# A change to a kernel

A Trainium2 kernel in raw Bass for eight cores. Each change is traced through the code before it is run; then its result is given, and at the end why.

## The inputs

From the reference program:

~~~python
kernel_name = 'mk_sandwich_d1_jaxref_r8_811da1'
~~~

The reference program's inputs, by name, type and shape, before any split over the cores:

~~~text
L0_attn_x: float32 [4, 1024, 128]
L0_attn_w_attn: float32 [384, 128]
L0_attn_b_attn: float32 [384]
L0_attn_w_proj: float32 [128, 128]
L0_attn_b_proj: float32 [128]
L0_attn_w_assign: float32 [64, 128]
L0_ffn_ln1_g: float32 [128]
L0_ffn_ln1_b: float32 [128]
L0_ffn_w_qkv: float32 [128, 384]
L0_ffn_b_qkv: float32 [384]
L0_ffn_w_o: float32 [128, 128]
L0_ffn_b_o: float32 [128]
L0_ffn_ln2_g: float32 [128]
L0_ffn_ln2_b: float32 [128]
L0_ffn_gate_w: float32 [128, 8]
L0_ffn_gate_b: float32 [8]
L0_ffn_W1: float32 [8, 128, 512]
L0_ffn_b1: float32 [8, 512]
L0_ffn_W2: float32 [8, 512, 128]
L0_ffn_b2: float32 [8, 128]
~~~

## The kernel

This version passes the check below. Parts that the changes do not touch are left out, as marked.

~~~python
import concourse.bass as bass
from concourse import mybir
from contextlib import ExitStack
P = 128
B, T, C = 4, 1024, 128
CORES = 8
OWN = B * T // CORES
H, D = 16, 8
HG, J = 4, 4
NT, NOWN = T // P, OWN // P
NCL, GS = 64, 32
NTPC = T // NCL
NCPG = GS // NTPC
NG = T // GS
E, DFF = 8, 512
FC = DFF // P
TK = T + NCL
PARTS = 3
PAIRS = [(1, 3), (1, 2), (1, 1), (2, 1), (3, 1), (2, 2)]
ROWS = len(PAIRS) * D
KROWS = ROWS + PARTS
MASK0 = 64
HW = 32
SCALE = float(D) ** -0.5
EPS = 1e-5
NEG = -1e30
fp32 = mybir.dt.float32
bf16 = mybir.dt.bfloat16
ALU = mybir.AluOpType
ACT = mybir.ActivationFunctionType
AX = mybir.AxisListType
def over(ap, n, axis=1):
    a = ap.unsqueeze(axis)
    s = list(a.shape)
    s[axis] = n
    return a.broadcast_to(s)
class Chain:
    def __init__(self, eng, sem):
        self.eng, self.sem, self.n = eng, sem, 0
# ... lines 40 to 45 left out
def program(nc, A, out):
    ctx = ExitStack()
    v = Buffers()
    with ctx:
        def sb(name, shape, dt=fp32):
            return ctx.enter_context(nc.sbuf_tensor(name, shape, dt))
        v.sem = lambda name: ctx.enter_context(nc.semaphore(name))
        dram = lambda name, shape: nc.dram_tensor(name, shape, bf16, kind="Internal").ap()
        v.q_dram = [dram(f"q_parts{s}", [H * D, len(PAIRS), n]) for s, n in ((1, T), (2, OWN))]
        v.k_dram = [dram(f"k_parts{s}", [H * D, len(PAIRS), n]) for s, n in ((1, TK), (2, T))]
        v.ps = ctx.enter_context(nc.psum_tensor("ps", [P, 8, 512], fp32))
        v.ident, v.identb = sb("ident", [P, P]), sb("identb", [P, P], bf16)
        v.X = sb("X", [P, NT, C])
        v.XN = sb("XN", [P, NT, C])
        v.Z = sb("Z", [P, NOWN, C])
        v.hT = sb("hT", [P, T])
        v.Qst = [sb(f"Qst{g}", [P, T // 512, J, 512], bf16) for g in range(HG)]
        v.Q2 = [q[:, 0, :, :].rearrange("p j n -> p (j n)").rearrange("p (h j n) -> p h j n", h=2, j=J) for q in v.Qst]
        v.Kst = [sb(f"Kst{g}", [P, J, TK], bf16) for g in range(HG)]
        v.Vst = sb("Vst", [P, NT, H, HW])
        v.Vcl = sb("Vcl", [P, H // 2, 2 * HW])
        work = sb("work", [P, 2 * (T + TK) + PARTS * (T + TK) // 2])
        place = [0]
# ... lines 69 to 75 left out
        v.ring = [carve(512) for _ in range(8)]
        v.Osb = [carve(512) for _ in range(2)]
        v.rec = carve(4 * J)
# ... lines 79 to 95 left out
        v.sm, v.wT, v.sm2 = sb("sm", [NT, P]), sb("wT", [NT, P]), sb("sm2", [NT, 2, E])
        v.Aw, v.cxT = sb("Aw", [P, NT, P]), sb("cxT", [P, P])
        v.Mneg, v.Mres = ([sb(f"{n}{i}", [P, J * 4]) for i in range(2)] for n in ("Mneg", "Mres"))
        v.Mpart = [sb(f"Mpart{i}", [P, PARTS * J * 4], bf16) for i in range(2)]
        v.MT = [sb(f"MT{i}", [PARTS * J * 4, P], bf16) for i in range(2)]
        v.was = sb("was", [P, NT, C])
        v.Y = v.was
        v.GL, v.red = sb("GL", [P, 6, NOWN, E]), sb("red", [P, 7, NOWN])
        v.EW = sb("EW", [P, NOWN, E])
        v.late = v.sem("late_loaded")
        v.experts_in = v.sem("experts_loaded")
        v.stacked = [[v.sem(f"stack{stage}_{g}_loaded") for g in range(HG)] for stage in (1, 2)]
        v.n_stacked = [0, 0]
        v.kc_stored = v.sem("clusters_parts_stored")
        v.stored = [v.sem(f"parts{stage}_stored") for stage in (1, 2)]
        prepare1(nc, A, v)
        attend(nc, 1, A, v)
        prepare2(nc, v)
        attend(nc, 2, A, v)
        route(nc, v)
        experts(nc, v, out)
def row_stats(dve, chain, v, src, n):
    for t in range(n):
        last = dve.bn_stats(v.stat[:, t, :], src(t))
    chain(last)
    for t in range(n):
        last = dve.bn_aggr(v.mv[:, t, :], v.stat[:, t, :])
# ... lines 123 to 125 left out
def prepare1(nc, A, v):
    S = {n: v.sem(f"p1_{n}") for n in (
# ... lines 128 to 137 left out
    v.n_stacked[0] = 16 * (3 + 2 + 1 + 1)
    Q, KL, KC = v.QF[:, :], v.KF[:, 0:T], v.KF[:, T:TK]
    with nc.Block() as block:
        @block.sync
        def _(sp):
            for n in range(2):
                sp.dma_start(v.X[:, n * 4:n * 4 + 4, :],
                             A["x"].rearrange("(t p) c -> p t c", p=P)[:, n * 4:n * 4 + 4, :]).then_inc(S[f"x{n}"], 16)
            for dst, src in early[0::2]:
                sp.dma_start(dst, src).then_inc(S["early"], 16)
            for g in range(2):
                constant_rows(sp, A, v, g)
            store_all(sp, qd, kd[:, :, 0:T], v, S, v.stored[0], T, T)
        @block.scalar
        def _(act):
            for dst, src in first:
                act.dma_start(dst, src).then_inc(S["first"], 16)
            for dst, src in early[1::2]:
                act.dma_start(dst, src).then_inc(S["early"], 16)
            act.wait_ge(S["aggr"], 1)
            act.activation(v.small[:, 0, :], v.mv[:, :, 1], ACT.Sqrt, bias=v.eps[:, 0:1]).then_inc(S["root"], 1)
            act.activation(v.small[:, 7, 0:1], v.eps[:, 0:1], ACT.Exp)
            act.wait_ge(S["turned"], 1)
            act.activation(v.hT[:, 0:512], v.ps[:, 0, :], ACT.Copy).then_inc(S["hT"], 1)
            act.wait_ge(S["turned"], 2)
            act.activation(v.hT[:, 512:T], v.ps[:, 1, :], ACT.Copy).then_inc(S["hT"], 1)
            act.wait_ge(S["shifted"], 1)
            act.activation(v.wT[:, :], v.sm[:, :], ACT.Exp).then_inc(S["ex"], 1)
            act.wait_ge(S["qf"], 1)
            act.activation(v.Qp[:, 0, :], Q, ACT.Copy).then_inc(S["q1"], 1)
            act.wait_ge(S["kf"], 1)
            act.activation(v.Kp[:, 0, 0:T], KL, ACT.Copy).then_inc(S["k1"], 1)
            act.wait_ge(S["qr"], 1)
            act.activation(v.Qp[:, 1, :], v.QR[:, :], ACT.Copy).then_inc(S["q2"], 1)
            act.wait_ge(S["kr"], 1)
            act.activation(v.Kp[:, 1, 0:T], v.KR[:, 0:T], ACT.Copy).then_inc(S["k2"], 1)
            act.wait_ge(S["cx_ps"], 1)
            act.activation(v.cxT[:, :], v.ps[:, 1, 0:P], ACT.Copy).then_inc(S["cx"], 1)
            for a in range(PARTS):
                act.wait_ge(S["kc1"], a + 1)
                store_part(act, kd[:, :, T:TK], 1, a, v.Kp[:, a, T:TK]).then_inc(v.kc_stored, 16)
        @block.gpsimd
        def _(pool):
            chain = Chain(pool, S["const"])
            chain(pool.memset(v.Vst[:, :, :, D:HW], 0.0))
            chain(pool.memset(v.Vcl[:, :, :], 0.0))
            chain(pool.memset(v.Vst[:, :, :, D:D + 1], 1.0))
            chain(pool.memset(v.Vcl[0:64, :, D:D + 1], 1.0))
            chain(pool.memset(v.Vcl[64:P, :, HW + D:HW + D + 1], 1.0))
            pool.wait_ge(S["q2"], 1)
            pool.tensor_tensor(v.Qp[:, 2, :], v.QR[:, :], v.Qp[:, 1, :], ALU.subtract).then_inc(S["q3"], 1)
# ... lines 189 to 294 left out
    at = [i for i, pair in enumerate(PAIRS) if pair[side] == a + 1]
    step = at[1] - at[0] if len(at) > 1 else 1
    return eng.dma_start(dram[:, at[0]:at[-1] + 1:step, :], over(src, len(at)))
def head_rows(dram, g):
    return dram[g * J * D:(g + 1) * J * D].rearrange("(j d) i n -> (d i) j n", j=J)
# ... lines 300 to 305 left out
def constant_rows(sp, A, v, g):
    qm, km = A["c_qrows"].bitcast(bf16), A["c_krows"].bitcast(bf16)
    for h in range(2):
        sp.dma_start(v.Qst[g][ROWS:P, h, :, :], over(qm[:, h * 512:h * 512 + 512], J)).then_inc(v.stacked[0][g], 16)
    sp.dma_start(v.Kst[g][ROWS:P, :, :], over(km, J)).then_inc(v.stacked[0][g], 16)
def late_loads(A, v):
    return [(v.bvrow[:, 1, :], A["b_v2"].partition_broadcast(P)), (v.w2[:, :], A["w_qkv2"]),
            (v.wp[:, :], A["w_proj"]), (v.wo[:, :], A["w_o"]),
            (v.bprow[:, :], A["b_proj"].partition_broadcast(P)), (v.borow[:, :], A["b_o"].partition_broadcast(P)),
            (v.gw[:, :], A["gate_w"]),
            (v.gbrow[:, :], A["gate_b"].partition_broadcast(P)), (v.iota[:, :], A["c_iota"]),
            (v.b1T[:, :, :], A["b1T"]), (v.b2b[:, :, :].rearrange("p e c -> p (e c)"), A["b2"].partition_broadcast(P))]
def expert_loads(A, v):
    return [(v.W1[:, :, :], A["W1"].rearrange("e p f -> p e f")),
            (v.W2[:, :, :, :].rearrange("p e f c -> p (e f) c"), A["W2"].rearrange("e (f p) c -> p (e f) c", p=P))]
def attend(nc, stage, A, v):
    S = {n: v.sem(f"a{stage}_{n}") for n in (
        "s1_full", "s1_free", "chain", "split", "turn", "mt", "rows0", "rows1", "s2_full", "exp", "av", "osb",
        "over", "normed")}
    full = stage == 2
    UNITS = 2 * HG
    QU = (OWN if full else T) // 2
    TILES = QU // P
    M = J * TILES
    PIECES = M if full else TILES
    CHUNKS = NT * J * QU // 512 if full else 2 + TILES
    START = PIECES + 3 if full else PIECES + 4
    LEAD = PIECES + 7 if full else 2 * PIECES + 2
    SPACED = (0, 1, 1, 2)
    TURN_AFTER, LAST_TURN_AFTER = (3, 3) if full else (2, 1)
    OVER_AFTER = 2 if full else 1
    LAG, GROUP = (8, 2) if full else (3, 1)
    RING = len(v.ring)
    SLOTS = 2
    place = lambda u: (u // 2, u % 2)
    queries = [v.Q2[g] if full else v.Qst[g] for g in range(HG)]
    def order():
        steps, waiting, due = [], [], []
        pieces = 0
        def look_ahead(want, c=0):
            nonlocal pieces
            while pieces < min(want, UNITS * PIECES):
                steps.append(("piece", pieces // PIECES, pieces % PIECES))
                pieces += 1
                if pieces == PIECES:
                    steps.append(("turn", 0, 0))
                elif pieces % PIECES == TURN_AFTER and pieces > 2 * PIECES:
                    steps.append(("turn", pieces // PIECES - 1, 0))
                if pieces == UNITS * PIECES:
                    due.append((c + LAST_TURN_AFTER, "turn", UNITS - 1, 0))
        def values(n):
            for w in waiting[:n]:
                steps.append(("av", *w))
                if w[1] == CHUNKS - 1:
                    steps.append(("copy", w[0], 0))
                    due.append((w[0] * CHUNKS + w[1] + LAG + OVER_AFTER, "over", w[0], 0))
            del waiting[:n]
        look_ahead(START)
        for c in range(UNITS * CHUNKS):
            steps.append(("chunk", c // CHUNKS, c % CHUNKS))
            waiting.append((c // CHUNKS, c % CHUNKS))
            look_ahead(LEAD + (c // 4 * 2 + SPACED[c % 4] if full else (c + 1) * PIECES // CHUNKS), c)
            if len(waiting) >= LAG:
                values(GROUP)
            for event in sorted(due):
                if event[0] <= c:
                    due.remove(event)
                    steps.append(event[1:])
        values(len(waiting))
        steps.extend(event[1:] for event in sorted(due))
        return steps
    STEPS = order()
    late, heavy = late_loads(A, v), expert_loads(A, v)
    v.n_late = 16 * len(late)
    with nc.Block() as block:
        @block.sync
        def _(sp):
            def load(g):
                for h in range(2):
                    half = head_rows(v.q_dram[stage - 1], g)[:, :, h * QU:h * QU + QU]
                    sp.dma_start(queries[g][0:ROWS, h, :, :], half).then_inc(v.stacked[stage - 1][g], 16)
                sp.dma_start(v.Kst[g][0:ROWS, :, 0:T], head_rows(v.k_dram[stage - 1][:, :, 0:T], g))\
                  .then_inc(v.stacked[stage - 1][g], 16)
                if not full:
                    sp.wait_ge(v.kc_stored, 16 * PARTS)
                    sp.dma_start(v.Kst[g][0:ROWS, :, T:TK], head_rows(v.k_dram[0][:, :, T:TK], g))\
                      .then_inc(v.stacked[0][g], 16)
            sp.wait_ge(v.stored[stage - 1], 16 * 2 * PARTS)
            for g in range(2):
                load(g)
            for u in range(UNITS):
                g, h = place(u)
                sp.wait_ge(S["mt"], u + 1)
                sp.dma_start(queries[g][ROWS:KROWS, h, :, :].rearrange("p j (t q) -> p (j t) q", q=P),
                             v.MT[u % SLOTS][0:PARTS * M, :]).then_inc(S[f"rows{u % SLOTS}"], 16)
                if u < HG - 2:
                    if not full:
                        constant_rows(sp, A, v, u + 2)
                    load(u + 2)
                if not full and u == SLOTS:
                    for dst, src in late:
                        sp.dma_start(dst, src).then_inc(v.late, 16)
                if full and u in (3, 5):
                    sp.dma_start(*heavy[u // 2 - 1]).then_inc(v.experts_in, 16)
            for s in range(SLOTS):
                sp.wait_ge(S[f"rows{s}"], 16 * (UNITS // SLOTS))
        def spare_bank(pe, turned, overs):
            for sem, n in (("mt", turned), ("normed", overs)):
                if n:
                    pe.wait_ge(S[sem], n)
        @block.tensor
        def _(pe):
            n1 = n2 = turned = overs = 0
            for kind, u, k in STEPS:
                g, h = place(u)
                Q, K = queries[g][:, h, :, :], v.Kst[g]
                if kind == "piece":
                    if k == 0:
                        pe.wait_ge(v.stacked[stage - 1][g], v.n_stacked[stage - 1])
                    if n1 >= 2:
                        pe.wait_ge(S["s1_free"], n1 - 1)
                    banks = v.ps[:, n1 % 2 * 2:n1 % 2 * 2 + 2, :]
                    if full:
                        t, j = k // J, k % J
                        for n in range(2):
                            last = pe.matmul(banks[:, n, :], Q[:, j, t * P:t * P + P],
                                             K[:, j, n * 512:n * 512 + 512], start=True, stop=True)
                    else:
                        q0, k0 = k * P, h * 512 + k * P
                        for j in range(J):
                            at = j % 2 * (P + NCL)
                            pe.matmul(banks[:, j // 2, at:at + P], Q[:, j, q0:q0 + P], K[:, j, k0:k0 + P],
                                      start=True, stop=True)
                            last = pe.matmul(banks[:, j // 2, at + P:at + P + NCL], Q[:, j, q0:q0 + P],
                                             K[:, j, T:TK], start=True, stop=True)
                    last.then_inc(S["s1_full"], 1)
                    n1 += 1
                elif kind == "turn":
                    pe.wait_ge(S["split"], u + 1)
                    spare_bank(pe, turned, overs)
                    pe.transpose(v.ps[0:PARTS * M, 7, 0:P // 2].bitcast(bf16), v.Mpart[u % SLOTS][:, 0:PARTS * M],
                                 v.identb[:, :])\
                      .then_inc(S["turn"], 1)
                    turned += 1
                elif kind == "chunk":
                    if k == 0:
                        pe.wait_ge(S[f"rows{u % SLOTS}"], 16 * (u // SLOTS + 1))
                    if n2 >= 2:
                        pe.wait_ge(S["exp"], n2 - 1)
                    o = v.ps[:, 4 + n2 % 2, :]
                    if full:
                        kt, j = k // 2, k % 2 * 2
                        for i in range(2):
                            last = pe.matmul(o[:, i * QU:i * QU + QU], K[:, j + i, kt * P:kt * P + P], Q[:, j + i, :],
                                             start=True, stop=True)
                    elif k < 2:
                        for i in range(2):
                            last = pe.matmul(o[64 * i:64 * i + 64, :], K[:, 2 * k + i, T:TK],
                                             Q[:, 2 * k + i, :], start=True, stop=True)
                    else:
                        q0, k0 = (k - 2) * P, h * 512 + (k - 2) * P
                        for j in range(J):
                            last = pe.matmul(o[:, j * P:j * P + P], K[:, j, k0:k0 + P], Q[:, j, q0:q0 + P],
                                             start=True, stop=True)
                    last.then_inc(S["s2_full"], 1)
                    n2 += 1
                elif kind == "av":
                    n = u * CHUNKS + k
                    pe.wait_ge(S["exp"], n + 1)
                    if k == 0 and u >= 1:
                        pe.wait_ge(S["osb"], u)
                    p = v.ring[n % RING]
                    if full:
                        kt = k // 2
                        for i in range(2):
                            j = k % 2 * 2 + i
                            last = pe.matmul(v.ps[HW * j:HW * j + HW, 6, 0:QU], v.Vst[:, kt, g * J + j, :],
                                             p[:, i * QU:i * QU + QU], start=kt == 0, stop=kt == NT - 1)
                    elif k < 2:
                        last = pe.matmul(v.ps[64 * k:64 * k + 64, 6, :], v.Vcl[:, g * 2 + k, :], p[:, :],
                                         start=True, stop=False, skip_group_check=True)
                    else:
# ... lines 488 to 501 left out
        def _(dve):
            chain = Chain(dve, S["chain"])
            n1 = 0
            for kind, u, k in STEPS:
                s = u % SLOTS
                if kind == "piece":
                    if k == 0 and u >= SLOTS:
                        dve.wait_ge(S["turn"], u - SLOTS + 1)
                    dve.wait_ge(S["s1_full"], n1 + 1)
                    banks = v.ps[:, n1 % 2 * 2:n1 % 2 * 2 + 2, :]
                    if full:
                        t, j = k // J, k % J
                        at = j * TILES + t
                        ins = dve.tensor_reduce(v.Mneg[s][:, at:at + 1], banks.rearrange("p a n -> p (a n)"),
                                                AX.X, ALU.max, negate=True)
                    else:
                        ins = dve.tensor_reduce(v.Mneg[s][:, :].rearrange("p (j t) -> p j t", j=J)[:, :, k],
                                                banks[:, :, 0:2 * (P + NCL)].rearrange("p a (j n) -> p a j n", j=2),
                                                AX.X, ALU.max, negate=True)
                    ins.then_inc(S["s1_free"], 1)
                    n1 += 1
                    if k == PIECES - 1:
                        m, r = v.Mneg[s][:, 0:M], v.Mres[s][:, 0:M]
                        part = [v.Mpart[s][:, a * M:a * M + M] for a in range(PARTS)]
                        dve.wait_ge(S["s1_free"], n1)
                        chain(dve.tensor_copy(part[0], m))
                        chain(dve.tensor_tensor(r, m, part[0], ALU.subtract))
                        chain(dve.tensor_copy(part[1], r))
                        dve.tensor_tensor(part[2], r, part[1], ALU.subtract).then_inc(S["split"], 1)
                elif kind == "turn":
                    if u >= SLOTS:
                        dve.wait_ge(S[f"rows{s}"], 16 * (u // SLOTS))
                    dve.wait_ge(S["turn"], u + 1)
                    dve.tensor_copy(v.MT[s][0:PARTS * M, :], v.ps[0:PARTS * M, 7, 0:P // 2].bitcast(bf16))\
                       .then_inc(S["mt"], 1)
                elif kind == "over":
                    g, h = place(u)
                    dve.wait_ge(S["over"], u + 1)
                    heads = v.ps[:, 7, 0:QU].rearrange("p (t j r) -> p t j r", t=TILES, j=J)
                    chain(dve.reciprocal(v.rec[:, 0:M], v.ps[:, 7, 0:QU].rearrange("p (n r) -> p n r", r=HW)[:, :, D]))
                    att = v.XN[:, h * TILES:h * TILES + TILES, g * J * D:(g + 1) * J * D]
                    dve.tensor_tensor(att.rearrange("p t (j d) -> p t j d", j=J), heads[:, :, :, 0:D],
                                      over(v.rec[:, 0:M].rearrange("p (t j) -> p t j", j=J), D, 3), ALU.mult)\
                       .then_inc(S["normed"], 1)
        @block.scalar
        def _(act):
            n = 0
            for kind, u, k in STEPS:
                if kind == "chunk":
                    act.wait_ge(S["s2_full"], n + 1)
                    if n >= RING:
                        act.wait_ge(S["av"], n - RING + 1)
                    act.activation(v.ring[n % RING][:, :], v.ps[:, 4 + n % 2, :], ACT.Exp, scale=SCALE)\
                       .then_inc(S["exp"], 1)
                    n += 1
                elif kind == "copy":
                    act.wait_ge(S["av"], (u + 1) * CHUNKS)
                    if u >= 2:
                        act.wait_ge(S["over"], u - 1)
                    act.activation(v.Osb[u % 2][:, 0:QU], v.ps[:, 6, 0:QU], ACT.Copy).then_inc(S["osb"], 1)
def project(pe, v, t, w):
    return pe.matmul(v.ps[:, t, 0:C], v.hT[:, t * P:t * P + P], w[:, :], start=True, stop=True)
def prepare2(nc, v):
    S = {n: v.sem(f"p2_{n}") for n in (
        "att_turned", "att0", "att1", "y_ps", "y", "z", "chain", "aggr", "root", "norm", "norm_s", "turned", "hT", "hTv",
        "q_ps", "k_ps", "v_ps", "qf", "kf", "q1", "k1",
        "qr", "kr", "q2", "k2", "q3", "k3", "const")}
    qd, kd = v.q_dram[1], v.k_dram[1]
    v.n_stacked[1] = 16 * 3
    Q, QR, K, KR = v.QF[:, 0:OWN], v.QR[:, 0:OWN], v.KF[:, 0:T], v.KR[:, 0:T]
    std, rstd, rz, vz, r2, rr, shift = (v.small[:, k, :] for k in range(7))
    col = lambda k: v.cols[:, k:k + 1]
    with nc.Block() as block:
        @block.tensor
        def _(pe):
            pe.wait_ge(v.late, v.n_late)
            for n in range(2):
                for t in range(n * 4, n * 4 + 4):
# ... lines 580 to 603 left out
        def _(act):
            act.wait_ge(S["att_turned"], 1)
            act.activation(v.hT[:, 0:512], v.ps[:, 6, :], ACT.Copy).then_inc(S["att0"], 1)
            for n, src in ((1, v.mv[:, :, 1]), (2, v.mv[:, :, 1]), (3, vz)):
                act.wait_ge(S["aggr"], n)
                act.activation(std, src, ACT.Sqrt, bias=v.eps[:, 0:1]).then_inc(S["root"], 1)
            act.wait_ge(S["aggr"], 4)
            for t in range(4, NT):
                act.activation(v.XN[:, t, :], v.X[:, t, :], ACT.Identity, bias=shift[:, t:t + 1], scale=rr[:, t:t + 1])\
                   .then_inc(S["norm_s"], 1)
            act.wait_ge(S["turned"], 1)
            act.activation(v.hT[:, 0:512], v.ps[:, 2, :], ACT.Identity, bias=col(v.B1), scale=col(v.G1))\
               .then_inc(S["hT"], 1)
            act.wait_ge(S["qf"], 1)
            act.activation(v.Qp[:, 0, 0:OWN], Q, ACT.Copy).then_inc(S["q1"], 1)
            act.wait_ge(S["kf"], 1)
            act.activation(v.Kp[:, 0, 0:T], K, ACT.Copy).then_inc(S["k1"], 1)
            act.wait_ge(S["qr"], 1)
            act.activation(v.Qp[:, 1, 0:OWN], QR, ACT.Copy).then_inc(S["q2"], 1)
            act.wait_ge(S["kr"], 1)
            act.activation(v.Kp[:, 1, 0:T], KR, ACT.Copy).then_inc(S["k2"], 1)
        @block.gpsimd
        def _(pool):
            chain = Chain(pool, S["const"])
            for g in range(HG):
                chain(pool.memset(v.Qst[g][:, 0, :, :].bitcast(fp32), 0.0))
            pool.wait_ge(S["q2"], 1)
            pool.tensor_tensor(v.Qp[:, 2, 0:OWN], QR, v.Qp[:, 1, 0:OWN], ALU.subtract).then_inc(S["q3"], 1)
            pool.wait_ge(S["z"], NOWN)
            pool.wait_ge(v.late, v.n_late)
            pool.tensor_tensor(v.Z[:, :, :], v.Z[:, :, :], over(v.borow[:, :], NOWN), ALU.add)
        @block.vector
# ... lines 636 to 693 left out
        def _(sp):
            store_all(sp, qd, kd, v, S, v.stored[1], OWN, T)
def route(nc, v):
    S = {n: v.sem(f"r_{n}") for n in (
# ... lines 698 to 702 left out
        def _(pe):
            for t in range(NOWN):
                last = pe.transpose(v.ps[:, 4, t * C:t * C + C], v.XN[:, t, :], v.ident[:, :])
            last.then_inc(S["att_turned"], 1)
            pe.wait_ge(S["att"], 1)
            for t in range(NOWN):
                project(pe, v, t, v.wo).then_inc(S["y_ps"], 1)
            for t in range(NOWN):
                pe.wait_ge(S["norm"], t + 1)
                last = pe.transpose(v.ps[:, 5, t * C:t * C + C], v.XN[:, t, :], v.ident[:, :])
            last.then_inc(S["turned"], 1)
        @block.scalar
        def _(act):
            act.wait_ge(S["att_turned"], 1)
            act.activation(v.hT[:, 0:OWN], v.ps[:, 4, :], ACT.Copy).then_inc(S["att"], 1)
            act.wait_ge(S["aggr"], 1)
            act.activation(std, v.mv[:, 0:NOWN, 1], ACT.Sqrt, bias=v.eps[:, 0:1]).then_inc(S["root"], 1)
            act.wait_ge(S["turned"], 1)
            act.activation(v.hT[:, 0:OWN], v.ps[:, 5, :], ACT.Identity, bias=col(v.B2), scale=col(v.G2))\
               .then_inc(S["hT"], 1)
        @block.vector
        def _(dve):
            chain = Chain(dve, S["chain"])
            for t in range(NOWN):
                dve.wait_ge(S["y_ps"], t + 1)
                dve.tensor_tensor(v.Z[:, t, :], v.Z[:, t, :], v.ps[:, t, 0:C], ALU.add).then_inc(S["added"], 1)
                if t >= 1:
                    dve.wait_ge(S["added"], t)
                    dve.bn_stats(v.stat[:, t - 1, :], v.Z[:, t - 1, :])
            dve.wait_ge(S["added"], NOWN)
            chain(dve.bn_stats(v.stat[:, NOWN - 1, :], v.Z[:, NOWN - 1, :]))
            for t in range(NOWN):
                last = dve.bn_aggr(v.mv[:, t, :], v.stat[:, t, :])
            last.then_inc(S["aggr"], 1)
            dve.wait_ge(S["root"], 1)
            chain(dve.reciprocal(rstd, std))
            for t in range(NOWN):
                dve.tensor_scalar(v.XN[:, t, :], v.Z[:, t, :], v.mv[:, t, 0:1], rstd[:, t:t + 1],
                                  ALU.subtract, ALU.mult).then_inc(S["norm"], 1)
def experts(nc, v, out):
    S = {n: v.sem(f"e_{n}") for n in (
# ... lines 744 to 781 left out
        def _(act):
            for e in range(E):
                if e == 1:
                    act.wait_ge(S["delta"], 1)
                    act.activation(v.red[:, 4, :], v.red[:, 3, :], ACT.Exp).then_inc(S["ex"], 1)
                if e >= 2:
                    act.wait_ge(S["out_ps"], e - 1)
                for f in range(FC):
                    act.wait_ge(S["hid_ps"], e * FC + f + 1)
                    act.activation(v.hid[e % 2 * FC + f][:, :], v.ps[:, f, :], ACT.Relu, bias=v.b1T[:, e, f:f + 1])\
                       .then_inc(S["relu"], 1)
            act.wait_ge(S["aggr"], 1)
            act.activation(std, v.mv[:, 0:NOWN, 1], ACT.Sqrt, bias=v.eps[:, 0:1]).then_inc(S["root"], 1)
# ... lines 795 to 856 left out
        def _(sp):
            sp.wait_ge(S["fin"], NOWN)
            sp.dma_start(out.rearrange("(t p) c -> p t c", p=P), v.Z[:, :, :]).then_inc(S["stored"], 16)
            sp.wait_ge(S["stored"], 16)
def constants(half):
# ... lines 862 to 864 left out
    def table(pos):
# ... lines 866 to 868 left out
        return np.ascontiguousarray(np.tile(a, (1, H)).T)
# ... lines 870 to 882 left out
    return {
# ... lines 884 to 888 left out
        "c_iota": np.tile(np.arange(E, dtype=f), (P, 1)),
# ... lines 890 to 892 left out
def kernel(**inputs):
# ... lines 894 to 910 left out
        b, half = core // 2, core % 2
# ... lines 912 to 917 left out
    A = {n[3:]: nc.dram_tensor(n, x.shape, mybir.dt.from_np(x.dtype), kind="ExternalInput").ap()
         for n, x in maps[0].items()}
    out = nc.dram_tensor("out_dram", (OWN, C), fp32, kind="ExternalOutput").ap()
# ... lines 921 to 924 left out
~~~

## The check

Each version is built for the chip and then run in the instruction-level simulator with its race detector on. The run must end, and the outputs must be finite and agree with the reference within bounds. A version can fail by a data race, a semaphore race, a deadlock, NaN or inf, wrong values, a read of memory that it has not written, or a refusal by the build. The simulator fills memory that was never written with NaN and refuses most reads of bytes that still belong to an earlier tile.

## Change 1, to the kernel above

~~~diff
--- before.py
+++ after.py
@@ -1,3 +1,4 @@
+import struct
 import concourse.bass as bass
 from concourse import mybir
 from contextlib import ExitStack
@@ -24,6 +25,7 @@
 SCALE = float(D) ** -0.5
 EPS = 1e-5
 NEG = -1e30
+TWO_ONES = struct.unpack("f", struct.pack("I", 0x3F803F80))[0]
 fp32 = mybir.dt.float32
 bf16 = mybir.dt.bfloat16
 ALU = mybir.AluOpType
@@ -60,8 +62,9 @@
         v.Z = sb("Z", [P, NOWN, C])
         v.hT = sb("hT", [P, T])
         v.Qst = [sb(f"Qst{g}", [P, T // 512, J, 512], bf16) for g in range(HG)]
-        v.Q2 = [q[:, 0, :, :].rearrange("p j n -> p (j n)").rearrange("p (h j n) -> p h j n", h=2, j=J) for q in v.Qst]
         v.Kst = [sb(f"Kst{g}", [P, J, TK], bf16) for g in range(HG)]
+        v.Q2 = [q[:, 0, 0:2, :].rearrange("p j n -> p (j n)") for q in v.Qst]
+        v.K2 = [k[:, :, :].rearrange("p j n -> p (j n)")[:, 0:2 * T].rearrange("p (j n) -> p j n", j=2) for k in v.Kst]
         v.Vst = sb("Vst", [P, NT, H, HW])
         v.Vcl = sb("Vcl", [P, H // 2, 2 * HW])
         work = sb("work", [P, 2 * (T + TK) + PARTS * (T + TK) // 2])
@@ -96,6 +99,7 @@
         v.sm, v.wT, v.sm2 = sb("sm", [NT, P]), sb("wT", [NT, P]), sb("sm2", [NT, 2, E])
         v.Aw, v.cxT = sb("Aw", [P, NT, P]), sb("cxT", [P, P])
         v.Mneg, v.Mres = ([sb(f"{n}{i}", [P, J * 4]) for i in range(2)] for n in ("Mneg", "Mres"))
+        v.Mhalf = [sb(f"Mhalf{i}", [P, 2, J * 4]) for i in range(2)]
         v.Mpart = [sb(f"Mpart{i}", [P, PARTS * J * 4], bf16) for i in range(2)]
         v.MT = [sb(f"MT{i}", [PARTS * J * 4, P], bf16) for i in range(2)]
         v.was = sb("was", [P, NT, C])
@@ -109,9 +113,9 @@
         v.kc_stored = v.sem("clusters_parts_stored")
         v.stored = [v.sem(f"parts{stage}_stored") for stage in (1, 2)]
         prepare1(nc, A, v)
-        attend(nc, 1, A, v)
+        attend1(nc, A, v)
         prepare2(nc, v)
-        attend(nc, 2, A, v)
+        attend2(nc, A, v)
         route(nc, v)
         experts(nc, v, out)
 def row_stats(dve, chain, v, src, n):
@@ -318,27 +322,23 @@
 def expert_loads(A, v):
     return [(v.W1[:, :, :], A["W1"].rearrange("e p f -> p e f")),
             (v.W2[:, :, :, :].rearrange("p e f c -> p (e f) c"), A["W2"].rearrange("e (f p) c -> p (e f) c", p=P))]
-def attend(nc, stage, A, v):
-    S = {n: v.sem(f"a{stage}_{n}") for n in (
+def attend1(nc, A, v):
+    S = {n: v.sem(f"a1_{n}") for n in (
         "s1_full", "s1_free", "chain", "split", "turn", "mt", "rows0", "rows1", "s2_full", "exp", "av", "osb",
         "over", "normed")}
-    full = stage == 2
     UNITS = 2 * HG
-    QU = (OWN if full else T) // 2
+    QU = T // 2
     TILES = QU // P
     M = J * TILES
-    PIECES = M if full else TILES
-    CHUNKS = NT * J * QU // 512 if full else 2 + TILES
-    START = PIECES + 3 if full else PIECES + 4
-    LEAD = PIECES + 7 if full else 2 * PIECES + 2
-    SPACED = (0, 1, 1, 2)
-    TURN_AFTER, LAST_TURN_AFTER = (3, 3) if full else (2, 1)
-    OVER_AFTER = 2 if full else 1
-    LAG, GROUP = (8, 2) if full else (3, 1)
+    PIECES = TILES
+    CHUNKS = 2 + TILES
+    START = PIECES + 4
+    TURN_AFTER, LAST_TURN_AFTER = 2, 1
+    OVER_AFTER = 1
+    LAG = 3
     RING = len(v.ring)
     SLOTS = 2
     place = lambda u: (u // 2, u % 2)
-    queries = [v.Q2[g] if full else v.Qst[g] for g in range(HG)]
     def order():
         steps, waiting, due = [], [], []
         pieces = 0
@@ -364,9 +364,9 @@
         for c in range(UNITS * CHUNKS):
             steps.append(("chunk", c // CHUNKS, c % CHUNKS))
             waiting.append((c // CHUNKS, c % CHUNKS))
-            look_ahead(LEAD + (c // 4 * 2 + SPACED[c % 4] if full else (c + 1) * PIECES // CHUNKS), c)
+            look_ahead(2 * PIECES + 2 + (c + 1) * PIECES // CHUNKS, c)
             if len(waiting) >= LAG:
-                values(GROUP)
+                values(1)
             for event in sorted(due):
                 if event[0] <= c:
                     due.remove(event)
@@ -375,38 +375,34 @@
         steps.extend(event[1:] for event in sorted(due))
         return steps
     STEPS = order()
-    late, heavy = late_loads(A, v), expert_loads(A, v)
+    late = late_loads(A, v)
     v.n_late = 16 * len(late)
     with nc.Block() as block:
         @block.sync
         def _(sp):
             def load(g):
                 for h in range(2):
-                    half = head_rows(v.q_dram[stage - 1], g)[:, :, h * QU:h * QU + QU]
-                    sp.dma_start(queries[g][0:ROWS, h, :, :], half).then_inc(v.stacked[stage - 1][g], 16)
-                sp.dma_start(v.Kst[g][0:ROWS, :, 0:T], head_rows(v.k_dram[stage - 1][:, :, 0:T], g))\
-                  .then_inc(v.stacked[stage - 1][g], 16)
-                if not full:
-                    sp.wait_ge(v.kc_stored, 16 * PARTS)
-                    sp.dma_start(v.Kst[g][0:ROWS, :, T:TK], head_rows(v.k_dram[0][:, :, T:TK], g))\
-                      .then_inc(v.stacked[0][g], 16)
-            sp.wait_ge(v.stored[stage - 1], 16 * 2 * PARTS)
+                    half = head_rows(v.q_dram[0], g)[:, :, h * QU:h * QU + QU]
+                    sp.dma_start(v.Qst[g][0:ROWS, h, :, :], half).then_inc(v.stacked[0][g], 16)
+                sp.dma_start(v.Kst[g][0:ROWS, :, 0:T], head_rows(v.k_dram[0][:, :, 0:T], g))\
+                  .then_inc(v.stacked[0][g], 16)
+                sp.wait_ge(v.kc_stored, 16 * PARTS)
+                sp.dma_start(v.Kst[g][0:ROWS, :, T:TK], head_rows(v.k_dram[0][:, :, T:TK], g))\
+                  .then_inc(v.stacked[0][g], 16)
+            sp.wait_ge(v.stored[0], 16 * 2 * PARTS)
             for g in range(2):
                 load(g)
             for u in range(UNITS):
                 g, h = place(u)
                 sp.wait_ge(S["mt"], u + 1)
-                sp.dma_start(queries[g][ROWS:KROWS, h, :, :].rearrange("p j (t q) -> p (j t) q", q=P),
+                sp.dma_start(v.Qst[g][ROWS:KROWS, h, :, :].rearrange("p j (t q) -> p (j t) q", q=P),
                              v.MT[u % SLOTS][0:PARTS * M, :]).then_inc(S[f"rows{u % SLOTS}"], 16)
                 if u < HG - 2:
-                    if not full:
-                        constant_rows(sp, A, v, u + 2)
+                    constant_rows(sp, A, v, u + 2)
                     load(u + 2)
-                if not full and u == SLOTS:
+                if u == SLOTS:
                     for dst, src in late:
                         sp.dma_start(dst, src).then_inc(v.late, 16)
-                if full and u in (3, 5):
-                    sp.dma_start(*heavy[u // 2 - 1]).then_inc(v.experts_in, 16)
             for s in range(SLOTS):
                 sp.wait_ge(S[f"rows{s}"], 16 * (UNITS // SLOTS))
         def spare_bank(pe, turned, overs):
@@ -418,26 +414,20 @@
             n1 = n2 = turned = overs = 0
             for kind, u, k in STEPS:
                 g, h = place(u)
-                Q, K = queries[g][:, h, :, :], v.Kst[g]
+                Q, K = v.Qst[g][:, h, :, :], v.Kst[g]
                 if kind == "piece":
                     if k == 0:
-                        pe.wait_ge(v.stacked[stage - 1][g], v.n_stacked[stage - 1])
+                        pe.wait_ge(v.stacked[0][g], v.n_stacked[0])
                     if n1 >= 2:
                         pe.wait_ge(S["s1_free"], n1 - 1)
                     banks = v.ps[:, n1 % 2 * 2:n1 % 2 * 2 + 2, :]
-                    if full:
-                        t, j = k // J, k % J
-                        for n in range(2):
-                            last = pe.matmul(banks[:, n, :], Q[:, j, t * P:t * P + P],
-                                             K[:, j, n * 512:n * 512 + 512], start=True, stop=True)
-                    else:
-                        q0, k0 = k * P, h * 512 + k * P
-                        for j in range(J):
-                            at = j % 2 * (P + NCL)
-                            pe.matmul(banks[:, j // 2, at:at + P], Q[:, j, q0:q0 + P], K[:, j, k0:k0 + P],
-                                      start=True, stop=True)
-                            last = pe.matmul(banks[:, j // 2, at + P:at + P + NCL], Q[:, j, q0:q0 + P],
-                                             K[:, j, T:TK], start=True, stop=True)
+                    q0, k0 = k * P, h * 512 + k * P
+                    for j in range(J):
+                        at = j % 2 * (P + NCL)
+                        pe.matmul(banks[:, j // 2, at:at + P], Q[:, j, q0:q0 + P], K[:, j, k0:k0 + P],
+                                  start=True, stop=True)
+                        last = pe.matmul(banks[:, j // 2, at + P:at + P + NCL], Q[:, j, q0:q0 + P],
+                                         K[:, j, T:TK], start=True, stop=True)
                     last.then_inc(S["s1_full"], 1)
                     n1 += 1
                 elif kind == "turn":
@@ -453,12 +443,7 @@
                     if n2 >= 2:
                         pe.wait_ge(S["exp"], n2 - 1)
                     o = v.ps[:, 4 + n2 % 2, :]
-                    if full:
-                        kt, j = k // 2, k % 2 * 2
-                        for i in range(2):
-                            last = pe.matmul(o[:, i * QU:i * QU + QU], K[:, j + i, kt * P:kt * P + P], Q[:, j + i, :],
-                                             start=True, stop=True)
-                    elif k < 2:
+                    if k < 2:
                         for i in range(2):
                             last = pe.matmul(o[64 * i:64 * i + 64, :], K[:, 2 * k + i, T:TK],
                                              Q[:, 2 * k + i, :], start=True, stop=True)
@@ -475,13 +460,7 @@
                     if k == 0 and u >= 1:
                         pe.wait_ge(S["osb"], u)
                     p = v.ring[n % RING]
-                    if full:
-                        kt = k // 2
-                        for i in range(2):
-                            j = k % 2 * 2 + i
-                            last = pe.matmul(v.ps[HW * j:HW * j + HW, 6, 0:QU], v.Vst[:, kt, g * J + j, :],
-                                             p[:, i * QU:i * QU + QU], start=kt == 0, stop=kt == NT - 1)
-                    elif k < 2:
+                    if k < 2:
                         last = pe.matmul(v.ps[64 * k:64 * k + 64, 6, :], v.Vcl[:, g * 2 + k, :], p[:, :],
                                          start=True, stop=False, skip_group_check=True)
                     else:
@@ -509,16 +488,9 @@
                         dve.wait_ge(S["turn"], u - SLOTS + 1)
                     dve.wait_ge(S["s1_full"], n1 + 1)
                     banks = v.ps[:, n1 % 2 * 2:n1 % 2 * 2 + 2, :]
-                    if full:
-                        t, j = k // J, k % J
-                        at = j * TILES + t
-                        ins = dve.tensor_reduce(v.Mneg[s][:, at:at + 1], banks.rearrange("p a n -> p (a n)"),
-                                                AX.X, ALU.max, negate=True)
-                    else:
-                        ins = dve.tensor_reduce(v.Mneg[s][:, :].rearrange("p (j t) -> p j t", j=J)[:, :, k],
-                                                banks[:, :, 0:2 * (P + NCL)].rearrange("p a (j n) -> p a j n", j=2),
-                                                AX.X, ALU.max, negate=True)
-                    ins.then_inc(S["s1_free"], 1)
+                    dve.tensor_reduce(v.Mneg[s][:, :].rearrange("p (j t) -> p j t", j=J)[:, :, k],
+                                      banks[:, :, 0:2 * (P + NCL)].rearrange("p a (j n) -> p a j n", j=2),
+                                      AX.X, ALU.max, negate=True).then_inc(S["s1_free"], 1)
                     n1 += 1
                     if k == PIECES - 1:
                         m, r = v.Mneg[s][:, 0:M], v.Mres[s][:, 0:M]
@@ -559,6 +531,236 @@
                     if u >= 2:
                         act.wait_ge(S["over"], u - 1)
                     act.activation(v.Osb[u % 2][:, 0:QU], v.ps[:, 6, 0:QU], ACT.Copy).then_inc(S["osb"], 1)
+def attend2(nc, A, v):
+    S = {n: v.sem(f"a2_{n}") for n in (
+        "slot_full", "slot_free", "chain", "chain_pool", "joined", "split", "rows0", "rows1", "s2_full", "exp", "av", "osb")}
+    spans = [(0, 0, 256), (0, 256, 256), (1, 0, 512), (2, 0, 512), (3, 0, 256), (3, 256, 256)]
+    UNITS = len(spans)
+    tiles = lambda u: spans[u][2] // P
+    keys = lambda u: 512 // spans[u][2]
+    stack = lambda u: v.Q2[spans[u][0]][:, 2 * spans[u][1]:2 * spans[u][1] + 2 * spans[u][2]].rearrange("p (j n) -> p j n", j=2)
+    loads_of = lambda g: 16 * 2 * (1 + sum(span[0] == g for span in spans))
+    steps_of = lambda u: NT // keys(u) * 2
+    pieces_of = lambda u: tiles(u) * 2 * 2
+    AHEAD, FIRST = 15, 11
+    TURN_AFTER, OVER_AFTER = 3, 1
+    LAG, GROUP = 2, 2
+    RING, BANKS = len(v.ring), 3
+    SLOTS = 2
+    def order():
+        steps, waiting, due = [], [], []
+        pieces = [(u, k) for u in range(UNITS) for k in range(pieces_of(u))]
+        fills = [(u, k) for u in range(UNITS) for k in range(steps_of(u))]
+        done = 0
+        def look_ahead(want, c):
+            nonlocal done
+            while done < min(want, len(pieces)):
+                u, k = pieces[done]
+                steps.append(("piece", u, k))
+                done += 1
+                if k == pieces_of(u) - 1:
+                    due.append((done + (0 if u == 0 else TURN_AFTER), "turn", u, 0))
+                for event in sorted(due):
+                    if event[0] <= done:
+                        due.remove(event)
+                        steps.append(event[1:])
+        look_ahead(FIRST, 0)
+        overs = []
+        for c, (u, k) in enumerate(fills):
+            steps.append(("fill", u, k))
+            waiting.append((u, k))
+            look_ahead(AHEAD + c, c)
+            if done == len(pieces) and due:
+                steps.extend(event[1:] for event in sorted(due))
+                due.clear()
+            if len(waiting) >= LAG + GROUP or c == len(fills) - 1:
+                while len(waiting) >= (LAG + GROUP if c < len(fills) - 1 else 1):
+                    for w in waiting[:GROUP]:
+                        assert w[0] == waiting[0][0]
+                    steps.append(("av", waiting[0][0], waiting[0][1] // GROUP))
+                    last = waiting[GROUP - 1]
+                    del waiting[:GROUP]
+                    if last[1] == steps_of(last[0]) - 1:
+                        steps.append(("copy", last[0], 0))
+                        overs.append((c + OVER_AFTER, last[0]))
+            for at, w in list(overs):
+                if at <= c:
+                    overs.remove((at, w))
+                    steps.append(("over", w, 0))
+        steps.extend(("over", w, 0) for at, w in overs)
+        return steps
+    STEPS = order()
+    slots = [(kind, u) for kind, u, k in STEPS if kind in ("piece", "turn", "over")]
+    turned, normed = ([slots.index((kind, u)) + 1 for u in range(UNITS)] for kind in ("turn", "over"))
+    heavy = expert_loads(A, v)
+    with nc.Block() as block:
+        @block.sync
+        def _(sp):
+            def load(g):
+                for i in range(2):
+                    rows = slice(64 * i, 64 * i + ROWS)
+                    for u in range(UNITS):
+                        if spans[u][0] == g:
+                            q0, nq = spans[u][1:]
+                            sp.dma_start(stack(u)[rows, :, :], head_rows(v.q_dram[1], g)[:, i::2, q0:q0 + nq])\
+                              .then_inc(v.stacked[1][g], 16)
+                    sp.dma_start(v.K2[g][rows, :, :], head_rows(v.k_dram[1], g)[:, i::2, :]).then_inc(v.stacked[1][g], 16)
+            sp.wait_ge(v.stored[1], 16 * 2 * PARTS)
+            for g in range(HG):
+                load(g)
+            sent = [0, 0]
+            for u in range(UNITS):
+                g, q0, nq = spans[u]
+                R = PARTS * 2 * tiles(u)
+                sp.wait_ge(S["slot_free"], turned[u])
+                for i in range(2):
+                    sp.dma_start(stack(u)[64 * i + ROWS:64 * i + KROWS, :, :].rearrange("p j (t q) -> p (j t) q", q=P),
+                                 v.MT[u % SLOTS][i * R:i * R + R, :]).then_inc(S[f"rows{u % SLOTS}"], 16)
+                sent[u % SLOTS] += 32
+                if u in (1, 2):
+                    sp.dma_start(*heavy[u - 1]).then_inc(v.experts_in, 16)
+            for s in range(SLOTS):
+                sp.wait_ge(S[f"rows{s}"], sent[s])
+        slot = lambda n: v.ps[:, n % 2 * 2:n % 2 * 2 + 2, :]
+        rows_in = lambda u: 32 * (u // SLOTS + 1)
+        @block.tensor
+        def _(pe):
+            n1 = n2 = groups = 0
+            def free_slot():
+                if n1 >= 2:
+                    pe.wait_ge(S["slot_free"], n1 - 1)
+                return slot(n1)
+            for kind, u, k in STEPS:
+                g, q0, nq = spans[u]
+                Q, K = stack(u), v.K2[g]
+                if kind == "piece":
+                    if k == 0:
+                        pe.wait_ge(v.stacked[1][g], loads_of(g))
+                    banks = free_slot()
+                    t, jp, half = k // 4, k // 2 % 2, k % 2
+                    for i in range(2):
+                        rows = slice(64 * i, 64 * i + KROWS)
+                        last = pe.matmul(banks[:, i, :], Q[rows, jp, t * P:t * P + P],
+                                         K[rows, jp, half * 512:half * 512 + 512], start=True, stop=True)
+                    last.then_inc(S["slot_full"], 1)
+                    n1 += 1
+                elif kind == "turn":
+                    R = PARTS * 4 * tiles(u)
+                    pe.wait_ge(S["split"], u + 1)
+                    banks = free_slot()
+                    ins = pe.transpose(banks[0:R, 0, 0:P // 2].bitcast(bf16), v.Mpart[u % SLOTS][:, 0:R], v.identb[:, :])
+                    ins.then_inc(S["slot_full"], 1)
+                    n1 += 1
+                elif kind == "fill":
+                    if k == 0:
+                        pe.wait_ge(S[f"rows{u % SLOTS}"], rows_in(u))
+                    if n2 >= 2:
+                        pe.wait_ge(S["exp"], n2 - 1)
+                    jp, kt = k % 2, k // 2 * keys(u)
+                    for a in range(keys(u)):
+                        for i in range(2):
+                            rows = slice(64 * i, 64 * i + KROWS)
+                            last = pe.matmul(v.ps[:, 4 + (n2 + i) % BANKS, a * nq:a * nq + nq],
+                                             K[rows, jp, (kt + a) * P:(kt + a) * P + P], Q[rows, jp, :],
+                                             start=True, stop=True)
+                    last.then_inc(S["s2_full"], 1)
+                    n2 += 2
+                elif kind == "av":
+                    groups += 1
+                    pe.wait_ge(S["exp"], 4 * groups)
+                    if k == 0 and u >= 1:
+                        pe.wait_ge(S["osb"], u)
+                    for a in range(keys(u)):
+                        kt = k * keys(u) + a
+                        for j in range(J):
+                            p = v.ring[(4 * (groups - 1) + j) % RING]
+                            last = pe.matmul(v.ps[HW * j:HW * j + HW, 7, 0:nq], v.Vst[:, kt, g * J + j, :],
+                                             p[:, a * nq:a * nq + nq], start=kt == 0, stop=kt == NT - 1)
+                    last.then_inc(S["av"], 1)
+                elif kind == "over":
+                    pe.wait_ge(S["osb"], u + 1)
+                    banks = free_slot()
+                    for t in range(tiles(u)):
+                        last = pe.transpose(banks[:, 0, t * P:t * P + P], v.Osb[u % 2][:, t * P:t * P + P], v.ident[:, :])
+                    last.then_inc(S["slot_full"], 1)
+                    n1 += 1
+        @block.vector
+        def _(dve):
+            chain = Chain(dve, S["chain"])
+            n1 = 0
+            for kind, u, k in STEPS:
+                s = u % SLOTS
+                g, q0, nq = spans[u]
+                if kind not in ("piece", "turn", "over"):
+                    continue
+                banks = slot(n1)
+                n1 += 1
+                if kind == "piece":
+                    t, jp, half = k // 4, k // 2 % 2, k % 2
+                    if k == 0 and u >= SLOTS:
+                        dve.wait_ge(S["joined"], u - SLOTS + 1)
+                    dve.wait_ge(S["slot_full"], n1)
+                    highest = v.Mhalf[s][:, half, 0:4 * tiles(u)].rearrange("p (i j t) -> p i j t", i=2, j=2)[:, :, jp, t]
+                    dve.tensor_reduce(highest, banks, AX.X, ALU.max, negate=True).then_inc(S["slot_free"], 1)
+                    if k == pieces_of(u) - 1:
+                        M = 4 * tiles(u)
+                        dve.wait_ge(S["slot_free"], n1)
+                        if u >= SLOTS:
+                            dve.wait_ge(S["split"], u - SLOTS + 1)
+                        dve.tensor_tensor(v.Mneg[s][:, 0:M], v.Mhalf[s][:, 0, 0:M], v.Mhalf[s][:, 1, 0:M], ALU.min)\
+                           .then_inc(S["joined"], 1)
+                elif kind == "turn":
+                    R = PARTS * 4 * tiles(u)
+                    if u >= SLOTS:
+                        dve.wait_ge(S[f"rows{s}"], rows_in(u - SLOTS))
+                    dve.wait_ge(S["slot_full"], n1)
+                    dve.tensor_copy(v.MT[s][0:R, :], banks[0:R, 0, 0:P // 2].bitcast(bf16)).then_inc(S["slot_free"], 1)
+                elif kind == "over":
+                    M = J * tiles(u)
+                    dve.wait_ge(S["slot_full"], n1)
+                    o = banks[:, 0, 0:nq]
+                    heads = o.rearrange("p (t j r) -> p t j r", t=tiles(u), j=J)
+                    chain(dve.reciprocal(v.rec[:, 0:M], o.rearrange("p (n r) -> p n r", r=HW)[:, :, D]))
+                    t0 = q0 // P
+                    att = v.XN[:, t0:t0 + tiles(u), g * J * D:(g + 1) * J * D]
+                    dve.tensor_tensor(att.rearrange("p t (j d) -> p t j d", j=J), heads[:, :, :, 0:D],
+                                      over(v.rec[:, 0:M].rearrange("p (t j) -> p t j", j=J), D, 3), ALU.mult)\
+                       .then_inc(S["slot_free"], 1)
+        @block.gpsimd
+        def _(pool):
+            chain = Chain(pool, S["chain_pool"])
+            for u in range(UNITS):
+                s, M = u % SLOTS, 4 * tiles(u)
+                m, r = (x[s][:, 0:M].rearrange("p (i n) -> p i n", i=2) for x in (v.Mneg, v.Mres))
+                by_part = v.Mpart[s][:, 0:PARTS * M].rearrange("p (i a n) -> p i a n", i=2, a=PARTS)
+                part = [by_part[:, :, a, :] for a in range(PARTS)]
+                pool.wait_ge(S["joined"], u + 1)
+                if u >= SLOTS:
+                    pool.wait_ge(S["slot_free"], turned[u - SLOTS])
+                chain(pool.tensor_copy(part[0], m))
+                chain(pool.tensor_tensor(r, m, part[0], ALU.subtract))
+                chain(pool.tensor_copy(part[1], r))
+                pool.tensor_tensor(part[2], r, part[1], ALU.subtract).then_inc(S["split"], 1)
+        @block.scalar
+        def _(act):
+            n = groups = 0
+            for kind, u, k in STEPS:
+                if kind == "fill":
+                    act.wait_ge(S["s2_full"], n // 2 + 1)
+                    for i in range(2):
+                        if n >= RING:
+                            act.wait_ge(S["av"], (n - RING) // 4 + 1)
+                        act.activation(v.ring[n % RING][:, :], v.ps[:, 4 + n % BANKS, :], ACT.Exp, scale=SCALE)\
+                           .then_inc(S["exp"], 1)
+                        n += 1
+                elif kind == "av":
+                    groups += 1
+                elif kind == "copy":
+                    nq = spans[u][2]
+                    act.wait_ge(S["av"], groups)
+                    if u >= 2:
+                        act.wait_ge(S["slot_free"], normed[u - 2])
+                    act.activation(v.Osb[u % 2][:, 0:nq], v.ps[:, 7, 0:nq], ACT.Copy).then_inc(S["osb"], 1)
 def project(pe, v, t, w):
     return pe.matmul(v.ps[:, t, 0:C], v.hT[:, t * P:t * P + P], w[:, :], start=True, stop=True)
 def prepare2(nc, v):
@@ -567,7 +769,6 @@
         "q_ps", "k_ps", "v_ps", "qf", "kf", "q1", "k1",
         "qr", "kr", "q2", "k2", "q3", "k3", "const")}
     qd, kd = v.q_dram[1], v.k_dram[1]
-    v.n_stacked[1] = 16 * 3
     Q, QR, K, KR = v.QF[:, 0:OWN], v.QR[:, 0:OWN], v.KF[:, 0:T], v.KR[:, 0:T]
     std, rstd, rz, vz, r2, rr, shift = (v.small[:, k, :] for k in range(7))
     col = lambda k: v.cols[:, k:k + 1]
@@ -626,7 +827,8 @@
         def _(pool):
             chain = Chain(pool, S["const"])
             for g in range(HG):
-                chain(pool.memset(v.Qst[g][:, 0, :, :].bitcast(fp32), 0.0))
+                chain(pool.memset(v.Q2[g].bitcast(fp32), 0.0))
+                chain(pool.memset(v.K2[g][3 * HW:P, :, :].bitcast(fp32), TWO_ONES))
             pool.wait_ge(S["q2"], 1)
             pool.tensor_tensor(v.Qp[:, 2, 0:OWN], QR, v.Qp[:, 1, 0:OWN], ALU.subtract).then_inc(S["q3"], 1)
             pool.wait_ge(S["z"], NOWN)
~~~

### Trace

1. Hunks in order.
 - `TWO_ONES`: fp32 whose bits are two bf16 values 0x3F80.
 - `Q2`: now [P, 1024], the first two j planes of `Qst[g]`. `K2`: [P, 2, 1024], the first 2048 columns of flat `Kst[g]`.
 - `Mhalf`: two [P, 2, 16] fp32 buffers.
 - `attend` becomes `attend1` (stage 1 branches kept) and `attend2`.
 - `attend2`: six spans, banks 0-3 as two slots, banks 4-6 for scores, bank 7 for values; semaphores `slot_full`, `slot_free`, `joined`, `split`, `rows0/1`, `s2_full`, `exp`, `av`, `osb`; Pool does the splitting.
 - `prepare2`: `n_stacked[1]` goes; Pool memsets `Q2` to 0 and `K2[96:128]` to `TWO_ONES`.

2. `attend1`. Constants with `full` false: QU 512, TILES 4, CHUNKS 6, START 8, LAG 3, `values(1)`, lead `2 * PIECES + 2`. Each equals the old stage 1 value, and `constant_rows`, `load` and the late loads keep their conditions. The `heavy` loads move to `attend2`. Nothing changes for stage 1.

3. Stage 2 operand bytes. Is every row of `rows = slice(64 * i, 64 * i + KROWS)` written? For i=0, K rows 0-47 come from `load`, and rows 48-50 keep the `constant_rows` data of stage 1 (values in left-out `constants`). For i=1, rows 64-111 come from `load`, and 112-114 from the memset `v.K2[g][3 * HW:P, :, :]`. Rows 96-111 are set first and overwritten by a load that follows `sp.wait_ge(v.stored[1], ...)`. Q rows 48-50 and 112-114 are zeroed by `v.Q2[g].bitcast(fp32)`. The matmuls start at partitions 0 and 64, and Pool touches only SBUF. The operands close.

4. Load counts. `loads_of(0)` = 16*2*(1+2) = 96. `load(0)` issues, per i, two Q DMAs and one K DMA: 6*16 = 96. For g=1: 64, against 4 DMAs. These agree.

5. Maxima layout. `highest` takes [P, 2] over i at (jp, t). The two halves are joined by `ALU.min` of negated maxima, which is the negated total maximum. Pool writes parts as (i a n), the transpose gives rows in that order, and the DMA sends `MT[i*R:i*R+R]`, 12 or 24 rows, as (a, j t). The destination is 3 partitions by 2*tiles runs. It matches.

6. Score banks. Fill n2=2 writes banks 6 and 4 and waits `exp >= 1`, so buffer 0 has left bank 4. Fill n2=4 writes banks 5 and 6, waiting `exp >= 3`: buffers 1 and 2 are done. The two row tiles of one fill always go to different banks, which the Trainium skill's PSUM page requires of concurrent row tiles. Closed by `pe.wait_ge(S["exp"], n2 - 1)`.

7. Ring. Buffer 8 waits `av >= 1`. The first av is emitted after fill 3, when four are waiting, and fill 4 produces buffer 8. Buffer 12 (fill 6) waits `av >= 2`, emitted after fill 5. No cycle here. Head order 4*(groups-1)+j agrees with j = 2*jp + i.

8. Now the schedule itself, by hand. `tiles` are 2, 2, 4, 4, 2, 2, so `pieces_of` = 8, 8, 16, 16, 8, 8, with cumulative ends 8, 16, 32, 48, 56, 64. `keys` are 2, 2, 1, 1, 2, 2, so `steps_of` = 8, 8, 16, 16, 8, 8, and units begin filling at c = 0, 8, 16, 32, 48, 56.

9. Is each unit's turn emitted before its first fill? `look_ahead(FIRST, 0)` emits 11 pieces; turn 0 follows piece 8 at once (`0 if u == 0`). Fill 0 comes after it. Good. Unit 1 ends at piece 16 and its turn is due at done = 19. After fill c, done = 15 + c, so turn 1 comes after fill 4, ahead of fill 8. Good.

10. Unit 2: its last piece is number 32 and its turn is due at done = 35. The loop appends `("fill", u, k)` before `look_ahead(AHEAD + c, c)`. After c = 15, done = 30. Then c = 16 appends ("fill", 2, 0), with two pieces of unit 2 not yet emitted. Piece 32 comes after fill 17, and turn 2 only after fill 20.

11. What does that fill wait for? `if k == 0: pe.wait_ge(S[f"rows{u % SLOTS}"], rows_in(u))`, with u = 2: `rows0 >= 32*(1+1) = 64`. Increments of `rows0`: unit 0 gives two DMAs, 32. Unit 2 gives the next 32, issued by sp after `sp.wait_ge(S["slot_free"], turned[2])`. `turned[2]` is the slot number of turn 2, whose transpose lies later in PE's own program.

12. Could another engine raise these counts? `slot_free` comes only from DVE, once per slot, and DVE's turn 2 waits for `slot_full` from PE's transpose. PE increments `slot_full` only in program order and stands at the wait with `rows0` = 32. DVE then waits for the next slot, sp for `slot_free`, Pool for `joined` 3, and ACT for `s2_full` or `av`. The cycle PE, DVE, sp, PE is closed and depends on no timing. Unit 3 has the same fault: turn 3 due at done 51, after fill 36, but its fills start at 32.

13. Does the flush `if done == len(pieces) and due` help? It needs done = 64, which is c = 49. It cannot reach unit 2.

14. Remaining places. Overs 3, 4 and 5 are adjacent slots after turn 5, and `v.rec` is rewritten by over 4's `reciprocal` with no wait on over 3's multiply. That is a same-engine write after read, at most possible as a race, and lies far past fill 16. `Osb` reuse is closed by `normed[u - 2]`, `Mneg` by the `split` wait, and `MT` by the `rows` wait.

15. Weighing: operands, counts and bank sharing close. The lookahead of 15 pieces is too short for a unit of 16 pieces plus its delayed turn, so PE waits at the first fill of unit 2 for rows that only its own later transpose can produce. This is certain on every schedule and is met before the `rec` question. A deadlock is the forecast.

Verdict before the run: it deadlocks (chance of passing: 3 in 100).

### Result

The version deadlocked.

~~~text
DeadlockException: Deadlock detected!
simulate(): machine quiescent with 7 timeline(s) still parked — deadlock:
  Core 0: DVE waits for PE, PE waits for SP, SP waits for DVE.
  Core 0: DVE is stuck at I-2596 (TensorReduce, kernel.py:704): a2_slot_full (Sem191) is 33 and must be >= 34. PE I-2040 (Matmult, kernel.py:643) would add 1, but comes 4 instructions after I-2035, where PE is stuck; 42 more instructions would add to it.
  Core 0: PE is stuck at I-2035 (EventSemaphore, just before kernel.py:663): a2_rows0 (Sem197) is 32 and must be >= 64. SP I-1772 (DMACopy, kernel.py:617) would add 16, but SP is stuck at it; 3 more instructions would add to it.
  Core 0: SP is stuck at I-1772 (DMACopy, kernel.py:617): a2_slot_free (Sem192) is 33 and must be >= 40. DVE I-2596 (TensorReduce, kernel.py:704) would add 1, but DVE is stuck at it; 42 more instructions would add to it.
  Core 0: PL is stuck at I-2729 (EventSemaphore, just before kernel.py:740): a2_joined (Sem195) is 2 and must be >= 3. DVE I-2601 (TensorTensor, kernel.py:710) would add 1, but comes 3 instructions after I-2596, where DVE is stuck; 3 more instructions would add to it.
  Core 0: ACT is stuck at I-2841 (EventSemaphore, just before kernel.py:753): a2_s2_full (Sem199) is 16 and must be >= 17. PE I-2037 (Matmult, kernel.py:663) would add 1, but comes 2 instructions after I-2035, where PE is stuck; 47 more instructions would add to it.
~~~

## Trying a fix

Steps 10 to 12 found it: PE's a2_rows0 wait (32, needs 64) is unit 2's first fill; SP's a2_slot_free wait (33, needs 40) is turned[2]. AHEAD must reach 35 pieces by c = 15, hence 20, which serves unit 3 too. Step 14's v.rec reuse also gets a wait.

~~~diff
--- before.py
+++ after.py
@@ -543,5 +543,5 @@
     steps_of = lambda u: NT // keys(u) * 2
     pieces_of = lambda u: tiles(u) * 2 * 2
-    AHEAD, FIRST = 15, 11
+    AHEAD, FIRST = 20, 11
     TURN_AFTER, OVER_AFTER = 3, 1
     LAG, GROUP = 2, 2
@@ -721,4 +721,6 @@
                     o = banks[:, 0, 0:nq]
                     heads = o.rearrange("p (t j r) -> p t j r", t=tiles(u), j=J)
+                    if u >= 1:
+                        dve.wait_ge(S["slot_free"], normed[u - 1])
                     chain(dve.reciprocal(v.rec[:, 0:M], o.rearrange("p (n r) -> p n r", r=HW)[:, :, D]))
                     t0 = q0 // P
~~~

Turn 2 comes at piece 35, after fill 15; turn 3 at piece 51, after fill 31; turns 1, 4 and 5 come earlier still. The counts in turned and normed are recomputed from STEPS. The added wait counts only earlier DVE increments, so it cannot close a cycle. What remains is a fault beyond fill 16 that the deadlock hid, perhaps in values or in left-out buffer overlaps; none shows in the printed lines. Chance of passing: 85 in 100.

The patched version passed the check.

The run confirms the cure as a whole: unit 2's first fill gets its rows and the check ends cleanly; the patched version was not run on a chip. All six unequal spans stay. The `v.rec` wait matters only at overs 4 and 5, whose reciprocals may no longer overlap the preceding multiply; at overs 1 to 3 other slots between already order it. No run tested that hunk alone, so its need is not proven.

## Why change 1 failed

The rule comes from the code: a wait in an engine's program must not need that engine's own later work. The cycle holds on every schedule, so a chip would hang too, the Trainium skill's unsatisfiable semaphore wait; not run.

Before the change every stage 2 unit had 8 pieces and 16 chunks. The chunk before unit u's first looked ahead to 8u + 15 pieces, and for units 1 to 6 turn u fell due at 8u + 11; turn 0 followed piece 8, and the last turn fell due three chunks after the last piece.

The trace in hindsight. The forecast was right, by the real cause; steps 10 to 12 decided it. The passing run of the patched version bears this out.

Step 3 rests on left-out `constants` for K rows 48-50; the patched version leaves those operands alone and its outputs agree with the reference.

The failing run stopped before over 4, so it does not settle step 14's doubt about `v.rec`. The patched version adds `dve.wait_ge(S["slot_free"], normed[u - 1])`, so the gap is closed there, but whether the check would have reported it stays open. The same stall for unit 3 (turn after fill 36, fills from 32) was not reached in the failing run.

To carry over. When a change gives a hand-built schedule units of unequal size, count for each unit whether the lookahead emits its last piece and delayed turn before its first consumer on the same engine.
